# A change to a kernel

A Trainium2 kernel in raw Bass. Each change is traced through the code before it is run; then its result is given, and at the end why.

## The inputs

From the reference program:

~~~python
kernel_name = 'mk_decoder_preln_d1_seqx_r8_495d3c'
~~~

The reference program's inputs, by name, type and shape:

~~~text
x: float32 [4, 256, 256]
ctx_512: float32 [4, 256, 64]
L0_attn_Wqkv: float32 [768, 256]
L0_attn_Wout: float32 [256, 256]
L0_xattn_Wq: float32 [64, 64]
L0_xattn_Wk: float32 [64, 64]
L0_xattn_gamma_raw: float32 []
L0_ffn_gate_w: float32 [256, 64]
L0_ffn_bias: float32 [64]
L0_ffn_w_gate: float32 [64, 256, 96]
L0_ffn_w_up: float32 [64, 256, 96]
L0_ffn_w_down: float32 [64, 96, 256]
L0_ffn_ws_gate: float32 [256, 96]
L0_ffn_ws_up: float32 [256, 96]
L0_ffn_ws_down: float32 [96, 256]
~~~

## The kernel

This version passes the check below. Parts that the changes do not touch are left out, as marked.

~~~python
from contextlib import ExitStack
import numpy as np
import concourse.bass as bass
from concourse import mybir
F32 = mybir.dt.float32
BF16 = mybir.dt.bfloat16
I32 = mybir.dt.int32
ALU = mybir.AluOpType
ACT = mybir.ActivationFunctionType
AX = mybir.AxisListType.X
P = 128
B, S, E = 4, 256, 256
T = B * S
NT = T // P
TPB = S // P
H, D = 16, 16
# ... lines 17 to 19 left out
NE, KE, FF = 64, 6, 96
NG, KG = 8, 4
CAP = 2 * (2 * 128 * KE // NE)
CP = 64
SCALE = 2.5
NP = NE // 2
EPG = 8
PPG = EPG // 2
NSM = NE // EPG
# ... lines 29 to 41 stand in the diff
NEG = -1e30
TERMS_Q = (0, 0, 0, 1, 1, 2)
TERMS_K = (0, 1, 2, 0, 1, 0)
KT = len(TERMS_Q) * D
HPC = P // D
# ... lines 47 to 55 left out
S_UNITS = [("S", 0, 0), ("S", 0, 1), ("S", 1, 0), ("S", 1, 1), ("S", 1, 2), ("S", 1, 3)]
T_UNITS = [("T", 1, 0), ("T", 0, 0), ("T", 0, 1), ("T", 1, 1), ("T", 0, 2), ("T", 0, 3)]
# ... lines 58 to 61 left out
NORMS = []
# ... lines 63 to 77 left out
AREAS["gen"] += [("pos", NG2 - 1)]
AREAS["proj"] += [("sd", 1)]
# ... lines 80 to 86 stand in the diff
        def sb(name, shape, dt=F32):
            return ctx.enter_context(nc.sbuf_tensor(name, shape, dt))
        def pb(name, shape):
            return ctx.enter_context(nc.psum_tensor(name, shape, F32))
        def sem(name):
            return ctx.enter_context(nc.semaphore(name))
        res = sb("res", [P, NT, E])
        rows = sb("rows", [P, NT, ROW])
        x3 = rows[:, :, 0:E]
        meta = rows[:, :, E:ROW].rearrange("p t (e v) -> p t e v", v=2)
        x3T = sb("x3T", [P, 2, T])
        adj = sb("adj", [P, NT, S])
        ring = sb("ring", [P, RA, 2, 2, 2, FF])
        ring_dn = sb("ring_dn", [P, RA, 2, E])
        identf = sb("identf", [P, P])
        identb = sb("identb", [P, P], BF16)
        tri = sb("tri", [P, P], BF16)
        ones = sb("ones", [P, P], BF16)
# ... lines 105 to 110 left out
        keep = sb("keep", [P, 4, NE])
        mv = sb("mv", [P, 3, TPB, 2])
        st6 = sb("st6", [P, TPB, 6])
        rstd = sb("rstd", [P, 3, TPB])
        srs = sb("srs", [P, TPB])
        gam = sb("gam", [P, 4])
# ... lines 117 to 123 stand in the diff
            n = int(np.prod(shape))
            words = n if dt != BF16 else (n + 1) // 2
            a = arena[:, at[phase]:at[phase] + words]
            at[phase] += words
            if dt != F32:
                a = a.bitcast(dt)
            names = "abcde"[:len(shape)]
            if len(shape) > 1:
                a = a.rearrange(f"p ({' '.join(names)}) -> p {' '.join(names)}",
                                **{k: v for k, v in zip(names[1:], shape[1:])})
            return a
        AT = "attention"
        wqkv = cut(AT, 2, 3 * E)
        cosb = cut(AT, S)
        sinb = cut(AT, S)
        xn = cut(AT, 2, TPB, E)
# ... lines 140 to 151 stand in the diff
        kst = [cut(AT, H, S, dt=BF16), kst1, late[:, 1]]
        vaug = cut(AT, 3, TPB, H, 32)
# ... lines 154 to 157 left out
        prob = cut(AT, 6, 1024)
        oT = cut(AT, 4, S)
        otok = cut(AT, TPB, E)
        onT = cut(AT, 2, S)
        rec = cut(AT, TPB, H)
        mix = otok
# ... lines 164 to 168 left out
        MO = "moe"
# ... lines 170 to 184 left out
        selb = cut(MO, 2 * NT - 1, NE, dt=BF16)
        wsel = cut(MO, NT, NE)
        wsum = cut(MO, NT)
        kept = cut(MO, NT, NE)
        goal = cut(MO, NT, NE)
# ... lines 190 to 210 stand in the diff
        fin = cut(MO, NZ, E)
        unit = pb("unit", [P, 2, 1024])
        proj = pb("proj", [P, 1024])
        gen = pb("gen", [P, 512])
        outp = pb("outp", [P, 512])
# ... lines 216 to 222 stand in the diff
        z_zeroed = sem("z_zeroed")
        ring_in = [sem(f"ring_in{i}") for i in range(RP)]
        slots_in = [sem(f"slots_in{i}") for i in range(NX)]
# ... lines 226 to 229 left out
        full = {a: sem(f"{a}_full") for a in AREAS}
        free = {"gen": sem("gen_free"), "proj": sem("proj_free"), "out": sem("out_free"),
                "unit": [sem("unit_free0"), sem("unit_free1")]}
# ... lines 233 to 244 stand in the diff
        index_ready = sem("index_ready")
        xt_full, xt_free, gu_full, act_ready, hid_ready, ht_full, ht_free, y_full, y_free = (
            sem(n) for n in ("xt_full", "xt_free", "gu_full", "act_ready", "hid_ready", "ht_full", "ht_free",
                             "y_full", "y_free"))
        fin_ready = sem("fin_ready")
        def filled(eng, area, name):
            eng.wait_ge(full[area], nth(area, name) + 1)
        def emptied(eng, area, name):
            n = nth(area, name)
            if area == "unit":
                eng.wait_ge(free["unit"][n % 2], n // 2 + 1)
            else:
                eng.wait_ge(free[area], n + 1)
        def unit_free(name):
            return free["unit"][nth("unit", name) % 2]
        def unit_at(name):
# ... lines 261 to 270 stand in the diff
        @block.sync
        def _(sp):
# ... lines 273 to 284 left out
            sp.dma_start(wsgu[:, :, :], ws_gu.rearrange("(c p) n -> p c n", p=P)).then_inc(moe_in, 16)
            sp.dma_start(wsdn[:, :], ws_dn).then_inc(moe_in, 16)
            sp.dma_start(biasb[:, :], bias.to_broadcast((P, NE))).then_inc(moe_in, 16)
# ... lines 288 to 320 stand in the diff
                        zv = z_dram.rearrange("(t p k) n -> t p k n", p=P, k=8)
                        for t in range(NT):
# ... lines 323 to 328 stand in the diff
                    ring_fill(p)
            def slots(g):
                if g >= NX:
                    sp.wait_ge(xt_full, PPG * (g - NX + 1))
                    sp.wait_ge(index_ready, g - NX + 1)
# ... lines 334 to 349 stand in the diff
            ov = out.rearrange("(t p) e -> t p e", p=P)
            def rows_in(i):
                t, cols = PIECES[i]
# ... lines 353 to 363 left out
        def _(pe):
# ... lines 365 to 420 left out
            def t_unit(b, key):
                _, kt, u = key
                claim("unit", (key, b))
                w = S - kt * P
                for j in range(1024 // w):
# ... lines 426 to 437 stand in the diff
                for j in range(4):
                    mm(outp[32 * j:32 * j + 32, c0:c0 + S], vaug[:, b % 3, 0, 4 * hg + j, :],
# ... lines 440 to 455 left out
            def units(n):
                def step(b):
# ... lines 458 to 464 stand in the diff
                        s_unit(b, S_UNITS[n])
                    if b >= 1 and n >= 3:
                        pv(b - 1, n - 3)
                return step
            def last_outputs(b):
# ... lines 470 to 531 left out
            def positions(n):
# ... lines 533 to 538 left out
                for j in range(t1):
                    last = mm(gen[:, t0 * NE:t1 * NE], ones[:, :] if j else tri[:, :], sf[:, (NT - 1 - j + t0) * NE:(NT - 1 - j + t1) * NE], start=(j == 0), stop=(j == t1 - 1))
# ... lines 541 to 551 stand in the diff
                    pe.wait_ge(xt_free, p - 1)
                for c in range(2):
# ... lines 554 to 559 stand in the diff
                    pe.wait_ge(hid_ready, p - 1)
# ... lines 561 to 565 left out
            def hidden(p):
# ... lines 567 to 569 left out
                nc.tensor.transpose(outp[0:FF, 0:P], hid[:, p % 2, :], identf[:, :]).then_inc(ht_full, 1)
            def down(p):
                pe.wait_ge(ht_free, p + 1)
# ... lines 573 to 580 stand in the diff
                   "D1a": adjacency_turned, "D1b": heads_by_token, "D1d": heads_by_dim, "D1e": project_out,
                   "D3a": transpose_x3, "D3b": router, "Sa": shared_in, "Sc": shared_out, "P": positions, **{f"U{n}": units(n) for n in range(6)}}
# ... lines 583 to 606 left out
        def _(sc):
            steps = [0]
            act_fn = nc.scalar.activation
            def link(ins):
                steps[0] += 1
                ins.then_inc(act_step, 1)
                sc.wait_ge(act_step, steps[0])
# ... lines 614 to 616 left out
            def similarity():
                sc.wait_ge(gamma_in, 16)
                act_fn(gam[:, 1:2], gam[:, 0:1], ACT.Sigmoid).then_inc(gamma_sig, 1)
                for u in range(2):
                    filled(sc, "unit", ("sim", u))
# ... lines 622 to 646 stand in the diff
                    filled(sc, "proj", ("otok", b - 1))
                nc.scalar.copy(oT[:, 2 * half:2 * half + 2, :].rearrange("p g s -> p (g s)"), outp[:, :]).then_inc(free["out"], 1)
            def exponentials(n):
                def step(m):
                    if m == 0:
                        return
                    b = m - 1
                    key = T_UNITS[n]
                    filled(sc, "unit", (key, b))
                    if b == 0 and n == 0:
                        filled(sc, "unit", ("sim", 1))
                    if b >= 1 and n == 0:
                        filled(sc, "out", (1, b - 1))
                    act_fn(prob[:, n, :], unit_at((key, b)), ACT.Exp, scale=D ** -0.5).then_inc(unit_free((key, b)), 1)
                    if n == 5:
                        head_outputs(b, 0)
                return step
            def last_outputs(m):
                if m >= 1:
                    head_outputs(m - 1, 1)
            def output_dims(b):
# ... lines 668 to 673 stand in the diff
                filled(sc, "gen", ("lg", b))
                nc.scalar.copy(logit[:, TPB * b:TPB * b + TPB, :], gen[:, 0:TPB * NE].rearrange("p (t e) -> p t e", t=TPB)).then_inc(free["gen"], 1)
            def scores(n):
# ... lines 677 to 681 left out
                act_fn(score[:, tiles, :], logit[:, tiles, :], ACT.Sigmoid).then_inc(score_ready, 1)
            def shared_silu(n):
# ... lines 684 to 696 stand in the diff
                    sc.wait_ge(gu_full, q + 1)
                    if q >= 2:
                        sc.wait_ge(hid_ready, q - 1)
# ... lines 700 to 708 left out
        def _(gp):
            steps = [0]
            def link(ins):
                steps[0] += 1
                ins.then_inc(pool_step, 1)
                gp.wait_ge(pool_step, steps[0])
            pool = nc.gpsimd
            link(pool.memset(cexp[:, 0:1], -0.5))
            link(pool.memset(identf[:, :], 0.0))
            pool.affine_select(out=identf[:, :], in_=identf[:, :], compare_op=ALU.not_equal, fill=1.0,
# ... lines 719 to 739 stand in the diff
                    end = pool.affine_select(out=sel, in_=sel, compare_op=ALU.not_equal, fill=1.0, base=-16 * j,
                                             pattern=[[-1, H], [0, P]], channel_multiplier=1)
                    if j < 2:
                        link(end)
                end.then_inc(const_ready, 1)
# ... lines 745 to 755 stand in the diff
                link(pool.memset(tri[:, :], 1.0))
                link(pool.affine_select(out=tri[:, :], in_=tri[:, :], compare_op=ALU.is_ge, fill=0.0, base=-1,
                                        pattern=[[1, P]], channel_multiplier=-1))
                link(pool.memset(ones[:, :], 1.0))
# ... lines 760 to 767 stand in the diff
                    return
                gp.wait_ge(shuffled, b)
                pool.tensor_tensor(qks, qks, sinb.unsqueeze(1).broadcast_to((P, 4, S)), ALU.mult).then_inc(sin_done, 1)
            def rope_sum(b):
                if b >= 1:
                    gp.wait_ge(sin_done, b + 1)
                    emptied(gp, "proj", ("qk", b))
                    pool.tensor_tensor(qkc, qkc, qks, ALU.add).then_inc(roped, 1)
# ... lines 776 to 809 stand in the diff
                link(pool.memset(epick, 3 * NEG))
                link(pool.memset(cand[:, :, NE:], 3 * NEG))
                pool.memset(selb[:, 0:NT - 1, :], 0.0).then_inc(pick_ready, 1)
            placements = [(t, k) for t in range(NT) for k in range(KE)]
            def place_rows(n):
                if n and len(placements) == NT * KE:
                    gp.wait_ge(blank_out, 16)
                for _ in range(min(n, len(placements))):
                    t, k = placements.pop(0)
                    gp.wait_ge(place_ready, [t0 <= t < t1 for t0, t1 in GROUPS].index(True) + 1)
# ... lines 820 to 840 stand in the diff
                pool.indirect_dma_start(out=z_dram, out_offset=bass.IndirectOffsetOnAxis(ap=rowi[:, p:p + 1], axis=0),
# ... lines 842 to 847 left out
        def _(ve):
            steps = [0]
            v = nc.vector
            def mark(ins):
                steps[0] += 1
                ins.then_inc(dve_step, 1)
                return steps[0]
            def need(n):
                ve.wait_ge(dve_step, n)
            def link(ins):
                need(mark(ins))
            def adjacency():
                rounds = (TOPA - 1) // 8
                col = (TOPA - 1) % 8
                for t in range(0, NT, 2):
                    ve.wait_ge(sim_ready, t // 4 + 1)
                    last = [0, 0]
                    for r in range(rounds + 1):
# ... lines 866 to 870 left out
                        for i in range(2):
                            if r < rounds:
# ... lines 873 to 879 stand in the diff
                        if i == 0:
                            end = mark(ins)
                    ins.then_inc(adj_row, 1)
# ... lines 883 to 889 left out
            def fill(n):
                for _ in range(n):
                    at_tile[0] = max(at_tile[0], next(filler))
            def stats(kind, b, src):
                k = int(kind[2]) - 1
# ... lines 895 to 932 stand in the diff
                if b >= 1:
                    ve.wait_ge(part2, b)
                pv = proj[:, :].rearrange("p (m s) -> p m s", m=4)
                ins = v.stream_shuffle(qks.rearrange("p m s -> p (m s)"), proj[:, :], [i ^ HPC for i in range(32)])
# ... lines 937 to 940 left out
                v.tensor_tensor(qkc, pv, cosb.unsqueeze(1).broadcast_to((P, 4, S)), ALU.mult).then_inc(free["proj"], 1)
# ... lines 942 to 944 left out
            def rope_sum(b):
# ... lines 946 to 949 left out
                v.tensor_tensor(qkc, qkc, qks, ALU.add).then_inc(roped, 1)
# ... lines 951 to 961 stand in the diff
                    if b >= 2:
                        filled(ve, "unit", (T_UNITS[-1], b - 2))
                    v.tensor_copy(nmT, genb[:, 0:S]).then_inc(free["gen"], 1)
            def maxima(i):
                def step(b):
                    if b == B:
                        return
                    key = S_UNITS[i]
                    _, t, u = key
                    n = P * (t + 1)
                    c = 1024 // n
                    filled(ve, "unit", (key, b))
                    v.tensor_reduce(nmax[:, t, c * u:c * u + c], unit_at((key, b)).rearrange("p (h k) -> p h k", k=n), axis=AX,
                                    op=ALU.max, negate=True).then_inc(unit_free((key, b)), 1)
                return step
# ... lines 977 to 989 left out
                v.tensor_tensor(adj_of(b), adj_of(b), gen[:, :].rearrange("p (t e) -> p t e", t=TPB), ALU.add).then_inc(free["gen"], 1)
# ... lines 991 to 998 left out
            def attention_residual(b):
                filled(ve, "gen", ("att", b))
                v.tensor_tensor(rows_of(b), rows_of(b), gen[:, :].rearrange("p (t e) -> p t e", t=TPB), ALU.add).then_inc(free["gen"], 1)
# ... lines 1002 to 1021 stand in the diff
                done = mark(v.tensor_tensor(sbias[:, ts], score[:, ts], biasb[:, :].unsqueeze(1).broadcast_to((P, nt, NE)), ALU.add))
# ... lines 1023 to 1103 left out
                v.tensor_tensor_scan(fl(rank[:, ts]), fl(keep[:, 0:nt, :]), fl(kept[:, ts]), 0.0, ALU.mult, ALU.add).then_inc(free["gen"], 1)
# ... lines 1105 to 1130 left out
                v.tensor_tensor(r, r, of, ALU.add).then_inc(free["proj"] if n else unit_free(("sd", 0)), 1)
            def slot_meta(g):
                ve.wait_ge(slots_in[g % NX], 32 * (g // NX + 1))
                if g == 0:
                    ve.wait_ge(moe_pads, 1)
# ... lines 1136 to 1149 stand in the diff
                if stage == "G":
                    route_some(b)
# ... lines 1152 to 1160 left out
            for p in range(NP + 3):
                if p < NP:
# ... lines 1163 to 1169 stand in the diff
                    if q >= 2:
                        ve.wait_ge(ht_full, q - 1)
                    v.tensor_tensor(hid[:, q % 2, :], act[:, q % 2, :], unit[:, 1, (q % 2) * 512 + FF:(q % 2) * 512 + 2 * FF], ALU.mult).then_inc(hid_ready, 1)
# ... lines 1173 to 1180 left out
            shared_add(1)
            for i, (t, cols) in enumerate(PIECES):
# ... lines 1183 to 1190 stand in the diff
    ang = np.concatenate([ang, ang], axis=-1).T
    sign = np.where(np.arange(D) % 2 == 0, -1.0, 1.0).astype(np.float32)[:, None]
    cos, sin = np.cos(ang).astype(np.float32), (np.sin(ang) * sign).astype(np.float32)
    return np.repeat(cos, HPC, axis=0), np.repeat(sin, HPC, axis=0)
# ... lines 1195 to 1204 left out
    ins = {
        "x": a(x).reshape(T, E),
        "cosT": cos, "sinT": sin,
        "ctxT": a(ctx_512).reshape(T, DC).T,
        "wxT": _np.stack([a(L0_xattn_Wq).T, a(L0_xattn_Wk).T]),
        "wqkvT": _np.concatenate([w.reshape(HPC, 2, D, E).transpose(1, 2, 0, 3).reshape(E, E) for w in wqk] + [a(L0_attn_Wqkv)[2 * E:]]).T,
# ... lines 1211 to 1229 left out
~~~

## The check

Each version is built for the chip and then run in the instruction-level simulator with its race detector on. The run must end, and the outputs must be finite and agree with the reference within bounds. A version can fail by a data race, a semaphore race, a deadlock, NaN or inf, wrong values, a read of memory that it has not written, or a refusal by the build. The simulator fills memory that was never written with NaN and refuses most reads of bytes that still belong to an earlier tile.

## Change 1, to the kernel above

~~~diff
--- before.py
+++ after.py
@@ -29,13 +29,13 @@
 GROUPS = ((0, 4), (4, 6), (6, 8))
 NG2 = len(GROUPS)
 RA = 8
-RP = 16
+RP = 22
 ROW = 3 * E // 2
 SLOTS = NE * CAP
 FAR = 16384
 NX = 4
 NY = 8
-NZ = 4
+NZ = 8
 PIECES = [(t, slice(0, E)) for t in range(NT - 1)] + [(NT - 1, slice(0, E // 2)), (NT - 1, slice(E // 2, E))]
 WARM = 14
 EPS = 1e-5
@@ -80,7 +80,6 @@
 def nth(area, name):
     return AREAS[area].index(name)
 def decoder_kernel(nc, x, cosT, sinT, ctxT, wxT, wqkvT, woT, gamma, gate_w, bias, w_gu, w_dn, ws_gu, ws_dn, out):
-    qk_dram = nc.dram_tensor("qk_parts", [B, 2, 3, P, TPB * S], BF16, kind="Internal").ap()
     slot_dram = nc.dram_tensor("slot_rows", [SLOTS, ROW], F32, kind="Internal").ap()
     z_dram = nc.dram_tensor("expert_rows", [T * 8, E], F32, kind="Internal").ap()
     with ExitStack() as ctx:
@@ -117,7 +116,10 @@
         blank = sb("blank", [P, ROW])
         zero = blank[:, 0:E]
         cexp = sb("cexp", [P, 2])
-        ARENA = 31680
+        shift = sb("shift", [P, 3, TPB])
+        grow = sb("grow", [P, TPB])
+        nmean = sb("nmean", [P, TPB])
+        ARENA = 31744
         arena = sb("arena", [P, ARENA])
         at = {"attention": 0, "moe": 0}
         def cut(phase, *shape, dt=F32):
@@ -140,12 +142,13 @@
         xnT = cut(AT, 2, 2, S)
         qkc = cut(AT, 4, S)
         qks = cut(AT, 4, S)
-        parts = cut(AT, 3, 4, S, dt=BF16)
+        parts = [cut(AT, 3, 4, S, dt=BF16),
+                 ring_dn[:, RA - 6:].rearrange("p r e n -> p (r e n)")[:, 0:6 * S].bitcast(BF16).rearrange("p (j a s) -> p j a s", j=3, a=4)]
         qst1, kst1 = cut(AT, H, S, dt=BF16), cut(AT, H, S, dt=BF16)
         simS = cut(AT, NT, S)
         work = cut(AT, 2, S)
         wo = cut(AT, 2, E)
-        masks = cut(AT, P, dt=BF16)
+        masks, masksT = cut(AT, P, dt=BF16), cut(AT, P, dt=BF16)
         sel = cut(AT, H, P, dt=BF16)
         late = ring[:, RA - 6:].rearrange("p r e c g f -> p (r e c g f)")[:, 0:H * S].bitcast(BF16).rearrange("p (a h s) -> p a h s", a=2, h=H)
         qst = [cut(AT, H, S, dt=BF16), qst1, late[:, 0]]
@@ -190,21 +193,20 @@
         rank = cut(MO, NT, NE)
         top8 = cut(MO, NT, 8)
         place = cut(MO, NT, 8, dt=I32)
-        assert at["moe"] <= 7680
+        assert at[MO] <= 7680
+        xg = arena[:, 0:NX * PPG * ROW].rearrange("p (x q w) -> p x q w", x=NX, q=PPG)
+        at[MO] = NX * PPG * ROW + PPG * (ROW + 4)
+        base = at[MO]
+        ring2 = cut(MO, RP - RA, 2 * 2 * 2 * FF + 2 * E)
         hsh = cut(MO, T)
         ssh = cut(MO, T)
         rowi = cut(MO, NP, dt=I32)
         wslot = cut(MO, NP)
-        xg = cut(MO, NX, PPG, ROW)
-        xg_flat = arena[:, at[MO] - NX * PPG * ROW:at[MO] + PPG * (ROW + 4)]
         xgT = cut(MO, 2, 2, P)
         act = cut(MO, 2, FF)
         hid = cut(MO, 2, FF)
         hidT = cut(MO, 2, P)
         yrow = cut(MO, NY, E)
-        base = at[MO]
-        ring2 = cut(MO, RP - RA, 2, 2, 2 * FF)
-        ring2_dn = cut(MO, RP - RA, 2, E)
         assert at[MO] <= ARENA
         at[MO] = base
         zin = cut(MO, NZ, KE, E)
@@ -216,7 +218,6 @@
         genb = gen[:, :].bitcast(BF16)
         x_in = [sem(f"x_in{b}") for b in range(B)]
         ctx_in, gamma_in, rope_in, wqkv_in, wo_in, moe_in = (sem(n) for n in ("ctx_in", "gamma_in", "rope_in", "wqkv_in", "wo_in", "moe_in"))
-        parts_out = [[sem(f"parts_out{b}_{j}") for j in range(3)] for b in range(B)]
         stack_in = [sem(f"stack_in{b}") for b in range(B)]
         blank_out = sem("blank_out")
         placed = [sem(f"placed{k}") for k in range(KE)]
@@ -233,12 +234,11 @@
         ident_ready, pads_ready, const_ready, order_ready, pick_ready, moe_pads = (
             sem(n) for n in ("ident_ready", "pads_ready", "const_ready", "order_ready", "pick_ready", "moe_pads"))
         zero_ready = sem("zero_ready")
-        gamma_sig = sem("gamma_sig")
-        var_ready, rstd_ready = sem("var_ready"), sem("rstd_ready")
+        gamma_sig, gamma_ready, vaug_ready = sem("gamma_sig"), sem("gamma_ready"), sem("vaug_ready")
+        var_ready, norm_ready, spread_ready = sem("var_ready"), sem("norm_ready"), sem("spread_ready")
         xn_ready, shuffled, sin_done, roped, part0, rest_ready, part1, part2 = (
             sem(n) for n in ("xn_ready", "shuffled", "sin_done", "roped", "part0", "rest_ready", "part1", "part2"))
-        shift_ready, prob_ready, sim_ready, adj_half, adj_row = (
-            sem(n) for n in ("shift_ready", "prob_ready", "sim_ready", "adj_half", "adj_row"))
+        shift_ready, sim_ready, adj_row = (sem(n) for n in ("shift_ready", "sim_ready", "adj_row"))
         x3_ready = sem("x3_ready")
         score_ready, sel_ready, place_ready = sem("score_ready"), sem("sel_ready"), sem("place_ready")
         sh_act = sem("sh_act")
@@ -261,10 +261,12 @@
             return unit[:, nth("unit", name) % 2, :]
         def gate_up_weights(p):
             s = p % RP
-            return ring[:, s].rearrange("p e c g f -> p e c (g f)") if s < RA else ring2[:, s - RA]
+            if s < RA:
+                return ring[:, s].rearrange("p e c g f -> p e c (g f)")
+            return ring2[:, s - RA, 0:8 * FF].rearrange("p (e c n) -> p e c n", e=2, c=2)
         def down_weights(p):
             s = p % RP
-            return ring_dn[:, s] if s < RA else ring2_dn[:, s - RA]
+            return ring_dn[:, s] if s < RA else ring2[:, s - RA, 8 * FF:].rearrange("p (e n) -> p e n", e=2)
         def probs_at(key):
             return prob[:, T_UNITS.index(key), :]
         block = ctx.enter_context(nc.Block())
@@ -288,33 +290,21 @@
             def ring_fill(p):
                 sp.dma_start(gate_up_weights(p).rearrange("p e c n -> p (e c n)"), w_gu[p]).then_inc(ring_in[p % RP], 16)
                 sp.dma_start(down_weights(p)[0:FF].rearrange("p e n -> p (e n)"), w_dn[p]).then_inc(ring_in[p % RP], 16)
-            def store(b, j):
+            def stack(b, j):
                 sp.wait_ge((part0, part1, part2)[j], b + 1)
-                sp.dma_start(qk_dram[b, :, j].rearrange("a p n -> p a n"), parts[:, j].rearrange("p (a c) s -> p a (c s)", a=2)).then_inc(parts_out[b][j], 16)
-            def load(b, newest):
-                sp.wait_ge(parts_out[b][newest], 16)
                 for a, dst, terms in ((0, qst, TERMS_Q), (1, kst, TERMS_K)):
-                    for n, m in ((0, 3), (3, 2), (5, 1)):
-                        if max(terms[n:n + m]) != newest:
-                            continue
-                        to = dst[b % 3][n * D:(n + m) * D].rearrange("p h s -> p (h s)")
-                        src = qk_dram[b, a].rearrange("j (d h) n -> (j d) (h n)", d=D)
-                        if m > 1 and terms[n] == terms[n + 1]:
-                            src = src[terms[n] * D:(terms[n] + 1) * D].unsqueeze(0).broadcast_to((m, D, H * S))
-                        else:
-                            src = src[terms[n] * D:(terms[n] + m) * D]
-                        sp.dma_start(to, src).then_inc(stack_in[b], 16)
-            later = {("A2d", 1): range(0, 1), ("A2d", 2): range(1, RA - 6), ("D3a", 1): range(RA - 6, RA), ("D3a", 3): range(RA, RP)}
+                    src = parts[b % 2][:, j, 2 * a:2 * a + 2, :].rearrange("p c s -> p (c s)")
+                    for n, term in enumerate(terms):
+                        if term == j:
+                            to = dst[b % 3][n * D:(n + 1) * D].rearrange("p (g c) s -> p g (c s)", c=2)
+                            sp.dma_start(to, src).then_inc(stack_in[b], 16)
+            later = {("A2d", 1): range(0, 1), ("A2d", 2): range(1, RA - 6), ("D3a", 1): range(RA - 6, RA + 5), ("D3a", 3): range(RA + 5, RP)}
             for stage, b in STEPS:
                 if stage == "A2d":
                     if b >= 3:
                         filled(sp, "unit", (T_UNITS[-1], b - 3))
-                    store(b, 0)
-                    store(b, 1)
-                    load(b, 0)
-                    store(b, 2)
-                    load(b, 1)
-                    load(b, 2)
+                    for j in range(3):
+                        stack(b, j)
                     if b == B - 1:
                         sp.wait_ge(zero_ready, 1)
                         sp.dma_start(slot_dram.rearrange("(a p) w -> p a w", p=P), blank[:, :].unsqueeze(1).broadcast_to((P, SLOTS // P, ROW))).then_inc(blank_out, 16)
@@ -323,6 +313,7 @@
                             sp.dma_start(zv[t, :, 0:KE, :], zero[:, :].unsqueeze(1).broadcast_to((P, KE, E))).then_inc(z_zeroed, 16)
                 if (stage, b) == ("D3a", 1):
                     filled(sp, "unit", (T_UNITS[-1], 2))
+                    sp.wait_ge(adj_row, B)
                 if (stage, b) == ("D3a", B - 1):
                     filled(sp, "gen", ("att", B - 1))
                 for p in later.get((stage, b), ()):
@@ -334,16 +325,16 @@
                 for e in range(2):
                     src = slot_dram[g * EPG * CAP:(g + 1) * EPG * CAP].rearrange("(q e s) w -> e s q w", e=2, s=CAP)[e]
                     sp.dma_start(xg[CP * e:CP * e + CAP, g % NX], src).then_inc(slots_in[g % NX], 16)
-            sp.wait_ge(moe_pads, 1)
             for k in range(KE):
                 sp.wait_ge(placed[k], 16 * NT)
             for g in range(NX):
                 slots(g)
-            for p in range(RP, NP):
-                sp.wait_ge(y_full, p - RP + 1)
-                ring_fill(p)
-                if p % PPG == 0 and p // PPG < NSM:
-                    slots(p // PPG)
+            for p in range(NP):
+                if p % PPG == PPG - 1 and p // PPG + NX < NSM:
+                    slots(p // PPG + NX)
+                if p + RP < NP:
+                    sp.wait_ge(y_full, p + 1)
+                    ring_fill(p + RP)
             for s in range(NY):
                 sp.wait_ge(scattered[s], 16 * (NP // NY))
             zv = z_dram.rearrange("(t p k) n -> t p k n", p=P, k=8)
@@ -426,12 +417,13 @@
                     h = 1024 // w * u + j
                     area = unit_at((key, b))[:, j * w:(j + 1) * w]
                     mm(area, kst[b % 3][0:KT, h, kt * P:(kt + 1) * P], qst[b % 3][0:KT, h, kt * P:S], start=True, stop=False)
+                    mm(area[:, 0:P], identb[:, :], masksT, start=False, stop=False)
                     last = mm(area, sel[:, h, :], nmT[:, kt * P:S], start=False, stop=True)
                 last.then_inc(full["unit"], 1)
             def pv(b, hg):
                 key0, key1 = ("T", 0, hg), ("T", 1, hg // 2)
-                order = T_UNITS
-                pe.wait_ge(prob_ready, 6 * b + max(order.index(key0), order.index(key1)) + 1)
+                emptied(pe, "unit", (key0, b))
+                emptied(pe, "unit", (key1, b))
                 if hg % 2 == 0:
                     claim("out", (hg // 2, b))
                 c0 = (hg % 2) * S
@@ -458,7 +450,7 @@
                     if n == 0 and b >= 1:
                         emptied(pe, "gen", ("mT", b - 1))
                     if n == 0 and b < B:
-                        pe.wait_ge(stack_in[b], 16 * 6)
+                        pe.wait_ge(stack_in[b], 16 * 2 * len(TERMS_Q))
                     if b >= 1:
                         t_unit(b - 1, T_UNITS[n])
                     if b < B:
@@ -541,11 +533,9 @@
                 last.then_inc(full["gen"], 1)
             def keep_clock(n):
                 for _ in range(n):
-                    mm(proj[:, 0:448], ones[:, :], selb.rearrange("p t e -> p (t e)")[:, 0:448], start=True, stop=True)
+                    mm(proj[:, 0:384], ones[:, :], ones[:, :].unsqueeze(1).broadcast_to((P, 3, P)), start=True, stop=True)
             def tokens_in(p):
                 g, q = divmod(p, PPG)
-                if p == 0:
-                    pe.wait_ge(moe_pads, 1)
                 if q == 0:
                     pe.wait_ge(slots_in[g % NX], 32 * (g // NX + 1))
                 if p >= 2:
@@ -554,6 +544,8 @@
                     last = nc.tensor.transpose(unit[:, 0, (p % 2) * 512 + c * P:(p % 2) * 512 + (c + 1) * P], xg[:, g % NX, q, c * P:(c + 1) * P], identf[:, :])
                 last.then_inc(xt_full, 1)
             def gate_up(p):
+                if p == 0:
+                    pe.wait_ge(moe_pads, 1)
                 pe.wait_ge(xt_free, p + 1)
                 pe.wait_ge(ring_in[p % RP], 32 * (p // RP + 1))
                 if p >= 2:
@@ -573,8 +565,8 @@
                 if p >= 2:
                     pe.wait_ge(y_free, p - 1)
                 for e in range(2):
-                    last = mm(proj[CP * e:CP * e + CP, (p % 2) * 512:(p % 2) * 512 + E], hidT[:, p % 2, CP * e:CP * (e + 1)],
-                              down_weights(p)[:, e, :], start=True, stop=True, tile_position=(0, CP * e))
+                    last = mm(proj[CP * e:CP * e + CP, (p % 2) * 512:(p % 2) * 512 + E], hidT[0:FF, p % 2, CP * e:CP * (e + 1)],
+                              down_weights(p)[0:FF, e, :], start=True, stop=True, tile_position=(0, CP * e))
                 last.then_inc(y_full, 1)
             run = {"X0": lambda b: context_projection(0), "X1": lambda b: context_projection(1), "X2": lambda b: similarity(),
                    "A1b": transpose_norm, "A1c": project_qk, "A1d": project_v, "MT": shifts_turned, "ME": last_outputs,
@@ -622,25 +614,45 @@
                     nc.scalar.copy(simS[:, 4 * u:4 * u + 4, :].rearrange("p t s -> p (t s)"), unit[:, u, :]).then_inc(sim_ready, 1)
                     act_fn(adj[:, 4 * u:4 * u + 4, :].rearrange("p t s -> p (t s)"), unit[:, u, :], ACT.Sigmoid,
                            scale=1.0 / (HC * (DC // HC) ** 0.5)).then_inc(free["unit"][u], 1)
+            def spread(dst, src, kind, b):
+                k = int(kind[2]) - 1
+                sc.wait_ge(norm_ready, NORMS.index((kind, b)) + 1)
+                for t in range(TPB):
+                    ins = act_fn(dst[:, t, :], src[:, t, :], ACT.Identity, bias=shift[:, k, t:t + 1], scale=rstd[:, k, t:t + 1])
+                return ins
+            def rows_of(b):
+                return res[:, TPB * b:TPB * b + TPB, :]
+            def norm1(b):
+                if b >= 2:
+                    filled(sc, "gen", ("xnT", b - 2))
+                spread(xn[:, b % 2], rows_of(b), "ln1", b).then_inc(xn_ready, 1)
+            def mixing(b):
+                if b == 0:
+                    sc.wait_ge(gamma_ready, 1)
+                sc.wait_ge(norm_ready, NORMS.index(("ln2", b)) + 1)
+                for t in range(TPB):
+                    ins = act_fn(mix[:, t, :], adj[:, TPB * b + t, :], ACT.Identity, bias=shift[:, 1, t:t + 1], scale=gam[:, 3:4])
+                ins.then_inc(spread_ready, 1)
+            def moe_input(b):
+                spread(x3[:, TPB * b:TPB * b + TPB, :], rows_of(b), "ln3", b).then_inc(x3_ready, 1)
             def norm_dims(b):
                 filled(sc, "gen", ("xnT", b))
                 nc.scalar.copy(xnT[:, b % 2].rearrange("p c s -> p (c s)"), gen[:, :]).then_inc(free["gen"], 1)
             def values(b):
                 filled(sc, "gen", ("v", b))
                 if b == 0:
-                    sc.wait_ge(pads_ready, 2)
+                    sc.wait_ge(vaug_ready, 1)
                 if b >= 3:
                     filled(sc, "out", (1, b - 3))
                 nc.scalar.copy(vaug[:, b % 3, :, :, 0:D], gen[:, :].rearrange("p (t h d) -> p t h d", t=TPB, h=H)).then_inc(free["gen"], 1)
             def first_part(b):
                 sc.wait_ge(roped, b + 1)
-                if b >= 1:
-                    for j in range(3):
-                        sc.wait_ge(parts_out[b - 1][j], 16)
-                nc.scalar.copy(parts[:, 0], qkc).then_inc(part0, 1)
+                if b >= 2:
+                    sc.wait_ge(stack_in[b - 2], 16 * 2 * len(TERMS_Q))
+                nc.scalar.copy(parts[b % 2][:, 0], qkc).then_inc(part0, 1)
             def second_part(b):
                 sc.wait_ge(rest_ready, b + 1)
-                nc.scalar.copy(parts[:, 1], qkc).then_inc(part1, 1)
+                nc.scalar.copy(parts[b % 2][:, 1], qkc).then_inc(part1, 1)
             def head_outputs(b, half):
                 filled(sc, "out", (half, b))
                 if b >= 1:
@@ -668,6 +680,7 @@
                 filled(sc, "gen", ("onT", b))
                 nc.scalar.copy(onT.rearrange("p c s -> p (c s)"), gen[:, :]).then_inc(free["gen"], 1)
             def x3_dims(b):
+                moe_input(b)
                 filled(sc, "gen", ("x3T", b))
                 nc.scalar.copy(x3T[:, :, b * S:(b + 1) * S], gen[:, :].rearrange("p (c s) -> p c s", c=2)).then_inc(free["gen"], 1)
             def logits(b):
@@ -684,13 +697,12 @@
                 filled(sc, "unit", ("sg", n))
                 act_fn(ssh[0:FF, n * 512:(n + 1) * 512], unit_at(("sg", n))[0:FF, 0:512], ACT.Silu).then_inc(sh_act, 1)
             run = {"X0": lambda b: copy_ctx("QT", cq), "X1": lambda b: copy_ctx("KT", ck), "X2": lambda b: similarity(),
-                   "A1b": norm_dims, "A1d": values, "A2b": first_part, "A2d": second_part, "ME": last_outputs,
+                   "A1a": norm1, "D2": mixing, "A1b": norm_dims, "A1d": values, "A2b": first_part, "A2d": second_part, "ME": last_outputs,
                    "D1d": output_dims, "D3a": x3_dims, "D3b": logits, "R": scores, "Sa": shared_silu, **{f"U{n}": exponentials(n) for n in range(6)}}
             for stage, b in STEPS:
                 if stage in run:
                     run[stage](b)
             shared_silu(1)
-            sc.wait_ge(moe_pads, 1)
             for p in range(NP + 3):
                 if 0 <= p - 1 < NP:
                     q = p - 1
@@ -719,21 +731,30 @@
                                base=0, pattern=[[-1, P]], channel_multiplier=1).then_inc(ident_ready, 1)
             gp.wait_ge(ident_ready, 1)
             def inverse_root(kind, b):
-                gp.wait_ge(var_ready, NORMS.index((kind, b)) + 1)
-                if NORMS.index((kind, b)):
-                    gp.wait_ge(rstd_ready, NORMS.index((kind, b)))
+                n = NORMS.index((kind, b))
                 k = int(kind[2]) - 1
+                gp.wait_ge(var_ready, n + 1)
+                if b >= 1:
+                    gp.wait_ge({"ln1": xn_ready, "ln2": spread_ready, "ln3": x3_ready}[kind], b)
+                pool.tensor_scalar(nmean[:, :], mv[:, k, :, 0], -1.0, None, ALU.mult)
                 link(pool.tensor_scalar(srs[:, :], mv[:, k, :, 1], EPS, None, ALU.add))
-                end = pool.tensor_tensor(rstd[:, k, :], srs[:, :], cexp[:, 0:1].broadcast_to((P, TPB)), ALU.pow)
+                link(pool.tensor_tensor(rstd[:, k, :], srs[:, :], cexp[:, 0:1].broadcast_to((P, TPB)), ALU.pow))
                 if kind == "ln2":
-                    link(end)
-                    end = pool.tensor_scalar(rstd[:, k, :], rstd[:, k, :], gam[:, 2:3], None, ALU.mult)
-                end.then_inc(rstd_ready, 1)
+                    link(pool.tensor_scalar(rstd[:, k, :], rstd[:, k, :], gam[:, 2:3], None, ALU.mult))
+                    link(pool.tensor_scalar(grow[:, :], rstd[:, k, :], 1.0, None, ALU.add))
+                pool.tensor_tensor(shift[:, k, :], nmean[:, :], rstd[:, k, :], ALU.mult).then_inc(norm_ready, 1)
+                gp.wait_ge(norm_ready, n + 1)
             def constants():
+                link(pool.memset(vaug.rearrange("p a t h d -> p (a t h d)"), 0.0))
+                pool.memset(vaug[:, :, :, :, D:D + 1].rearrange("p a t h o -> p (a t h) o"), 1.0).then_inc(vaug_ready, 1)
+                gp.wait_ge(vaug_ready, 1)
                 link(pool.tensor_copy(identb[:, :], identf[:, :]))
                 link(pool.memset(masks, 0.0))
                 link(pool.affine_select(out=masks, in_=masks, compare_op=ALU.is_ge, fill=NEG, base=0,
                                         pattern=[[-1, P]], channel_multiplier=1))
+                link(pool.memset(masksT, 0.0))
+                link(pool.affine_select(out=masksT, in_=masksT, compare_op=ALU.is_ge, fill=NEG, base=0,
+                                        pattern=[[1, P]], channel_multiplier=-1))
                 link(pool.memset(nmp, 0.0))
                 link(pool.memset(sel, 0.0))
                 for j in range(3):
@@ -745,11 +766,8 @@
             def gamma_constants():
                 gp.wait_ge(gamma_sig, 1)
                 link(pool.tensor_scalar(gam[:, 2:3], gam[:, 1:2], -1.0, 1.0, ALU.mult, ALU.add))
-                link(pool.tensor_scalar(gam[:, 3:4], gam[:, 1:2], 0.5, None, ALU.mult))
-                for u in range(2):
-                    emptied(gp, "unit", ("sim", u))
-                    half = adj[:, 4 * u:4 * u + 4, :].rearrange("p t s -> p (t s)")
-                    pool.tensor_scalar(half, half, gam[:, 3:4], None, ALU.mult).then_inc(adj_half, 1)
+                pool.tensor_scalar(gam[:, 3:4], gam[:, 1:2], 0.5, None, ALU.mult).then_inc(gamma_ready, 1)
+                gp.wait_ge(gamma_ready, 1)
                 link(pool.memset(blank[:, :], 0.0))
                 pool.memset(blank[:, E:ROW].rearrange("p (e v) -> p e v", v=2)[:, :, 1], float(FAR)).then_inc(zero_ready, 1)
             def moe_constants():
@@ -760,8 +778,7 @@
                 link(pool.iota(ebase[:, :], pattern=[[-CAP, NE]], base=FAR, channel_multiplier=0, allow_small_or_imprecise_dtypes=True))
                 link(pool.iota(tok8[:, :], pattern=[[8 * P, NT]], base=-1, channel_multiplier=8, allow_small_or_imprecise_dtypes=True))
                 link(pool.memset(keep[:, :, :], 1.0))
-                link(pool.memset(keep[:, :, 0:1], 0.0))
-                pool.memset(ring_dn[FF:P].rearrange("p a e n -> p (a e n)"), 0.0).then_inc(order_ready, 1)
+                pool.memset(keep[:, :, 0:1], 0.0).then_inc(order_ready, 1)
                 gp.wait_ge(order_ready, 1)
             def times_sin(b):
                 if b == 0:
@@ -776,34 +793,18 @@
             def first_rest(b):
                 if b >= 1:
                     gp.wait_ge(part0, b + 1)
-                    pool.tensor_tensor(qkc, qkc, parts[:, 0], ALU.subtract).then_inc(rest_ready, 1)
+                    pool.tensor_tensor(qkc, qkc, parts[b % 2][:, 0], ALU.subtract).then_inc(rest_ready, 1)
             def third_part(b):
                 if b >= 1:
                     gp.wait_ge(part1, b + 1)
-                    pool.tensor_tensor(parts[:, 2], qkc, parts[:, 1], ALU.subtract).then_inc(part2, 1)
+                    pool.tensor_tensor(parts[b % 2][:, 2], qkc, parts[b % 2][:, 1], ALU.subtract).then_inc(part2, 1)
                 if b == 1:
                     gamma_constants()
                 if b == 2:
                     moe_constants()
-            def norm1(b):
-                inverse_root("ln1", b)
-                if b == 0:
-                    constants()
-            def causal(n):
-                def step(m):
-                    if m == 0:
-                        return
-                    key = T_UNITS[n]
-                    emptied(gp, "unit", (key, m - 1))
-                    w = S - key[1] * P
-                    v = prob[:, n, :].rearrange("p (h q) -> p h q", q=w)[:, :, 0:P]
-                    pool.affine_select(out=v, in_=v, compare_op=ALU.is_ge, fill=0.0, base=0,
-                                       pattern=[[0, 1024 // w], [1, P]], channel_multiplier=-1).then_inc(prob_ready, 1)
-                return step
             def routing_constants(_):
                 filled(gp, "gen", ("v", B - 1))
-                for j in range(3):
-                    gp.wait_ge(parts_out[B - 1][j], 16)
+                gp.wait_ge(stack_in[B - 1], 16 * 2 * len(TERMS_Q))
                 filled(gp, "unit", (T_UNITS[-1], 1))
                 link(pool.memset(gsum, NEG))
                 link(pool.memset(gpick, NEG))
@@ -820,21 +821,19 @@
                     pool.indirect_dma_start(out=slot_dram, out_offset=bass.IndirectOffsetOnAxis(ap=place[:, t, k:k + 1], axis=0),
                                             in_=rows[:, t, :], in_offset=None, bounds_check=SLOTS - 1,
                                             oob_is_err=False).then_inc(placed[k], 16)
-            run = {"V": routing_constants, "Z": place_rows, "A1a": norm1, "A2a": times_sin, "A2b": rope_sum, "A2c": first_rest, "A2d": third_part,
-                   "D1e": lambda b: inverse_root("ln2", b), "D2": lambda b: inverse_root("ln3", b), **{f"U{n}": causal(n) for n in range(6)}}
+            run = {"V": routing_constants, "Z": place_rows, "A1a": lambda b: inverse_root("ln1", b), "A2a": times_sin, "A2b": rope_sum, "A2c": first_rest, "A2d": third_part,
+                   "D1e": lambda b: inverse_root("ln2", b), "D2": lambda b: inverse_root("ln3", b)}
             for stage, b in STEPS:
+                if (stage, b) == ("A1b", 0):
+                    constants()
                 if stage in run:
                     run[stage](b)
             place_rows(NT * KE - TPB * KE - (NT * KE - len(placements)))
             gp.wait_ge(x3_ready, B)
-            emptied(gp, "gen", ("onT", B - 1))
             filled(gp, "gen", ("att", B - 1))
-            link(pool.memset(hidT, 0.0))
+            link(pool.memset(xgT, 0.0))
             link(pool.memset(rowi, FAR))
-            link(pool.memset(wslot, 0.0))
-            link(pool.memset(ring2_dn[FF:P].rearrange("p a e n -> p (a e n)"), 0.0))
-            link(pool.memset(xg[32:64, :, :, 0:E], 0.0))
-            pool.memset(xg[96:128, :, :, 0:E], 0.0).then_inc(moe_pads, 1)
+            pool.memset(wslot, 0.0).then_inc(moe_pads, 1)
             place_rows(TPB * KE)
             def scatter(p):
                 gp.wait_ge(y_free, p + 1)
@@ -873,7 +872,7 @@
                                 need(last[i])
                                 last[i] = mark(v.match_replace(work[:, i, :], best[:, i, :], simS[:, t + i, :] if r == 0 else work[:, i, :], NEG))
                                 yield t
-                    ve.wait_ge(adj_half, t // 4 + 1)
+                    emptied(ve, "unit", ("sim", t // 4))
                     for i in range(2):
                         need(last[i])
                         ins = v.scalar_tensor_tensor(adj[:, t + i, :], simS[:, t + i, :], best[:, i, col:col + 1], adj[:, t + i, :], ALU.is_ge, ALU.mult)
@@ -895,38 +894,25 @@
                 if NORMS.index((kind, b)):
                     ve.wait_ge(var_ready, NORMS.index((kind, b)))
                 ends = [mark(v.bn_stats(st6[:, t, :], src[:, t, :])) for t in range(TPB)]
+                if kind == "ln1" and b:
+                    ve.wait_ge(xn_ready, b)
+                if kind == "ln3" and b:
+                    ve.wait_ge(x3_ready, b)
                 for t in range(TPB):
                     need(ends[t])
                     ins = v.bn_aggr(mv[:, k, t, :], st6[:, t, :])
                 ins.then_inc(var_ready, 1)
-            def normalise(dst, src, kind, b):
-                k = int(kind[2]) - 1
-                ve.wait_ge(rstd_ready, NORMS.index((kind, b)) + 1)
-                for t in range(TPB):
-                    ins = v.tensor_scalar(dst[:, t, :], src[:, t, :], mv[:, k, t, 0:1], rstd[:, k, t:t + 1], ALU.subtract, ALU.mult)
-                return ins
             def pads():
                 v.memset(ctxs[DC:P, :], 0.0)
                 v.memset(wx[DC:P, :, :], 0.0)
                 v.memset(wx[0:DC, :, DC:P], 0.0).then_inc(pads_ready, 1)
-            def value_pads():
-                link(v.memset(vaug.rearrange("p a t h d -> p (a t h d)"), 0.0))
-                v.memset(vaug[:, :, :, :, D:D + 1].rearrange("p a t h o -> p (a t h) o"), 1.0).then_inc(pads_ready, 1)
             def rows_of(b):
                 return res[:, TPB * b:TPB * b + TPB, :]
             def adj_of(b):
                 return adj[:, TPB * b:TPB * b + TPB, :]
             def norm1_stats(b):
                 ve.wait_ge(x_in[b], 16)
-                if b >= 1:
-                    ve.wait_ge(xn_ready, b)
                 stats("ln1", b, rows_of(b))
-            def norm1(b):
-                if b >= 2:
-                    filled(ve, "gen", ("xnT", b - 2))
-                normalise(xn[:, b % 2], rows_of(b), "ln1", b).then_inc(xn_ready, 1)
-                if b == 0:
-                    value_pads()
             def rope_products(b):
                 filled(ve, "proj", ("qk", b))
                 ve.wait_ge(rope_in, 32)
@@ -951,11 +937,11 @@
             def first_rest(b):
                 if b == 0:
                     ve.wait_ge(part0, 1)
-                    v.tensor_tensor(qkc, qkc, parts[:, 0], ALU.subtract).then_inc(rest_ready, 1)
+                    v.tensor_tensor(qkc, qkc, parts[0][:, 0], ALU.subtract).then_inc(rest_ready, 1)
             def third_part(b):
                 if b == 0:
                     ve.wait_ge(part1, 1)
-                    v.tensor_tensor(parts[:, 2], qkc, parts[:, 1], ALU.subtract).then_inc(part2, 1)
+                    v.tensor_tensor(parts[0][:, 2], qkc, parts[0][:, 1], ALU.subtract).then_inc(part2, 1)
             def shifts_turned(b):
                 if b >= 1:
                     filled(ve, "gen", ("mT", b - 1))
@@ -1002,20 +988,20 @@
                 emptied(ve, "gen", ("att", b))
                 stats("ln2", b, rows_of(b))
             def mixing(b):
-                link(normalise(mix, rows_of(b), "ln2", b))
-                link(v.tensor_tensor(mix, mix, adj_of(b), ALU.add))
-                link(v.tensor_tensor(rows_of(b), rows_of(b), mix, ALU.add))
+                ve.wait_ge(norm_ready, NORMS.index(("ln2", b)) + 1)
+                ve.wait_ge(spread_ready, b + 1)
+                for t in range(TPB):
+                    r = res[:, TPB * b + t, :]
+                    end = mark(v.scalar_tensor_tensor(r, r, grow[:, t:t + 1], mix[:, t, :], ALU.mult, ALU.add))
+                need(end)
                 stats("ln3", b, rows_of(b))
-            def moe_input(b):
-                normalise(x3[:, TPB * b:TPB * b + TPB, :], rows_of(b), "ln3", b).then_inc(x3_ready, 1)
             def routing(n):
                 t0, t1 = GROUPS[n]
                 nt = t1 - t0
                 ts = slice(t0, t1)
                 gs = slice(t0 * NG, t1 * NG)
                 if n == 0:
-                    for j in range(3):
-                        ve.wait_ge(parts_out[B - 1][j], 16)
+                    ve.wait_ge(stack_in[B - 1], 16 * 2 * len(TERMS_Q))
                     filled(ve, "gen", ("v", B - 1))
                     ve.wait_ge(pick_ready, 1)
                 ve.wait_ge(score_ready, n + 1)
@@ -1136,14 +1122,14 @@
                 cols = slice(PPG * g, PPG * (g + 1))
                 for e in range(2):
                     first = (g % NX) * PPG * ROW + E + 2 * (EPG * g + e)
-                    some = xg_flat[CP * e:CP * e + CAP, first:first + PPG * (ROW + 4)].rearrange("p (q w) -> p q w", q=PPG)
+                    some = arena[CP * e:CP * e + CAP, first:first + PPG * (ROW + 4)].rearrange("p (q w) -> p q w", q=PPG)
                     v.tensor_copy(wslot[CP * e:CP * e + CAP, cols], some[:, :, 0])
                     ins = v.tensor_copy(rowi[CP * e:CP * e + CAP, cols], some[:, :, 1])
                 ins.then_inc(index_ready, 1)
             pads()
-            run = {"A1a": norm1_stats, "A1b": norm1, "A2a": rope_products, "A2b": rope_sum, "A2c": first_rest, "A2d": third_part,
+            run = {"A1a": norm1_stats, "A2a": rope_products, "A2b": rope_sum, "A2c": first_rest, "A2d": third_part,
                    "MT": shifts_turned, "MS": shift_parts, "D1a": add_transposed, "D1c": head_average, "D1e": attention_residual,
-                   "D2": mixing, "D3a": moe_input, "R": route_next, "Sb": shared_hidden, "Sd": shared_add, **{f"U{n}": maxima(n) for n in range(6)}}
+                   "D2": mixing, "R": route_next, "Sb": shared_hidden, "Sd": shared_add, **{f"U{n}": maxima(n) for n in range(6)}}
             for stage, b in STEPS:
                 if stage == "F":
                     fill(b)
@@ -1163,7 +1149,10 @@
                     ve.wait_ge(xt_full, p + 1)
                     if p >= 2:
                         ve.wait_ge(gu_full, p - 1)
-                    v.tensor_copy(xgT[:, p % 2], unit[:, 0, (p % 2) * 512:(p % 2) * 512 + E].rearrange("p (c s) -> p c s", c=2)).then_inc(xt_free, 1)
+                    if p == 0:
+                        ve.wait_ge(moe_pads, 1)
+                    v.tensor_copy(xgT[:, p % 2].rearrange("p c (e s) -> p (c e) s", e=2)[:, :, 0:CAP],
+                                  unit[:, 0, (p % 2) * 512:(p % 2) * 512 + E].rearrange("p (a s) -> p a s", a=4)[:, :, 0:CAP]).then_inc(xt_free, 1)
                 if 0 <= p - 1 < NP:
                     q = p - 1
                     ve.wait_ge(act_ready, q + 1)
@@ -1183,8 +1172,13 @@
                 ve.wait_ge(z_in[i % NZ], 16 * (i // NZ + 1))
                 if i >= NZ:
                     ve.wait_ge(out_done[i % NZ], 16 * (i // NZ))
-                link(v.reduce_sum(fin[:, i % NZ, cols], zin[:, i % NZ, :, cols].rearrange("p k e -> p e k"), axis=AX))
-                v.tensor_tensor(fin[:, i % NZ, cols], fin[:, i % NZ, cols], res[:, t, cols], ALU.add).then_inc(fin_ready, 1)
+                z = zin[:, i % NZ]
+                half = mark(v.tensor_tensor(z[:, 0:3, cols], z[:, 0:3, cols], z[:, 3:6, cols], ALU.add))
+                need(half)
+                pair = mark(v.tensor_tensor(z[:, 0, cols], z[:, 0, cols], z[:, 1, cols], ALU.add))
+                rest = mark(v.tensor_tensor(z[:, 2, cols], z[:, 2, cols], res[:, t, cols], ALU.add))
+                need(rest)
+                v.tensor_tensor(fin[:, i % NZ, cols], z[:, 0, cols], z[:, 2, cols], ALU.add).then_inc(fin_ready, 1)
 def rope_tables():
     inv = 1.0 / np.float32(10000.0) ** (np.arange(0, D, 2, dtype=np.float32) / np.float32(D))
     ang = np.outer(np.arange(S, dtype=np.float32), inv.astype(np.float32)).astype(np.float32)
~~~

### Trace

1. The diff, in order.
- RP 16→22 and NZ 4→8; `qk_dram` goes; `shift`, `grow`, `nmean` are new; ARENA grows by 64 words.
- `parts` becomes two buffers, the second inside `ring_dn`; `masksT` is new.
- MoE layout: `xg` lies over arena words 0:6144, and `ring2`, `hsh`, `ssh` and others move.
- Semaphores: `parts_out`, `rstd_ready`, `prob_ready`, `adj_half` go; `gamma_ready`, `vaug_ready`, `norm_ready`, `spread_ready` come.
- SP: direct `stack` DMAs, earlier ring fills, new refill loop.
- PE: mask matmul in `t_unit`, new `pv` waits, `keep_clock` operand, K=96 in `down`.
- ScalarE takes over normalising; GpSimd loses `causal` and several pads; VectorE gets new mixing, `xgT` copy and final sum.

2. Space. Attention gains only `masksT`, 128 bf16 = 64 words, matching ARENA. MoE: 6144 + 4·388 = 7696; ring2 14·1280 gives 25616; hsh 26640; ssh 27664; rowi and wslot 27728; xgT 28240; act and hid 28624; hidT 28880; yrow 30928, below 31744. The `zin`/`fin` overlay ends at 7696 + 12288 + 2048 = 22032, inside ring2. Printed SBUF tensors total 52208 words = 208832 bytes, against about 212992 usable by the Trainium skill's SBUF page. Growth is 296 bytes before padding. Lines 105 to 110 are left out, so the full total cannot be formed.

3. Stacks. `src` is [128, 512] and `to` is [16, 8, 512]. Host weights order columns as (c, d, hpc), so partition d·8+g maps to row d, heads 2g+c. The destination `(g c)` agrees. Each j issues one DMA per matching term: 3+2+1 = 6 per operand, 12 in all, 192 increments. PE waits `16 * 2 * len(TERMS_Q)` = 192, the full total, as the DMA page requires. Reuse of `parts[b % 2]` waits for `stack_in[b - 2]` at 192.

4. Is `parts[1]` overwritten by ring fills? It is ring_dn slots 2 to 4, live for b=1 and 3. Early fills take slots 0 and 1. Slots 2 to 12 wait for `(T_UNITS[-1], 2)`, issued in U5 with b=3, after PE waited `stack_in[3]` in U0. That covers batch 3. The old `ring_dn[FF:P]` memset is gone, and `down` now reads only `0:FF`.

5. Ring2 slots 0 to 4 reach 7696:14096, over qst1, kst1, simS and part of work. Batch 1 stacks are finished by that T unit. simS and work need `adj_row` at B=4; adjacency increments once for t=0,2,4,6, exactly four. No later SP work is visible behind adjacency, so this wait makes no cycle. Later slots wait for `att` of batch 3, after PE's last use of wo, sel, vaug and prob.

6. hsh and ssh now lie at 25616:27664, inside prob, where before they lay over qst1. Could shared unit 0 run while batch 3 probabilities live there? `Sa`, `Sb` positions are in STEPS, which is left out. Nothing printed shows that overlap; this remains an open uncertainty.

7. Causal masking. `masksT` keeps q−k ≥ 0 and fills NEG elsewhere. Area rows are k, and its first 128 columns are the diagonal block, so `mm(area[:, 0:P], identb[:, :], masksT, start=False, stop=False)` masks q<k before Exp. Bits were set by the preceding start=True matmul over that area. `pv` waits on `emptied` for both keys, which Exp increments, so removed `prob_ready` is replaced. At hg=2 keys are indices 3 and 4, already issued at n=5.

8. Normalisation. GpSimd writes rstd and shift = −mean·rstd, then `norm_ready`. ScalarE computes rstd·x+shift. For b≥1 GpSimd waits on xn, spread or x3 completion before reusing row k. `nmean` reuse is closed by the final `norm_ready` wait. `grow` is read by VectorE before it issues the ln3 statistics, and ln2 of the next batch waits for later `var_ready`. VectorE's reuse of mv for ln1 and ln3 has explicit waits; for ln2 its earlier `norm_ready` wait covers it.

9. Mixing algebra: r·(1+rstd) + adj·0.5σ + shift, where rstd and shift already include 1−σ. This equals the old sum with adj no longer prescaled. `mix` aliases otok; ScalarE waited for `onT` in D1d, so PE has finished reading it, and VectorE waits `spread_ready`. adjacency's former `adj_half` becomes `emptied` on `sim`, incremented by the sigmoid that writes adj.

10. `vaug`: GpSimd memsets, then `vaug_ready`, which ScalarE waits for at b=0. The removed `pads_ready` second increment had its printed waiter changed too.

11. xg pad partitions. Slot loads write 48 of each 64 partitions, and the pad memset is gone. Does the transpose read unwritten bytes? Words 0:6144 are exactly wqkv 1536, cosb and sinb 512, xn, xnT, qkc and qks 1024 each, all written on 128 partitions earlier. Pad tokens become columns 48:64, and the new copy takes only `0:CAP`. The rest of xgT is zero from the memset, ordered by VectorE's `moe_pads` wait. Thus pad outputs remain zero and their rowi remains FAR.

12. xg overlays routing buffers. SP waits every `placed[k]` at 128 before loading, so placement reads are over. `keep_clock` no longer reads selb; its rhs has 3·128 = 384 columns, matching proj. Metadata reads reach at most 4608+1164+383 = 6155 by loose bound; actual g=7 first is 4990, plus 3·388+1 = 6155, and 4608+3·384+383 = 6143 is the row end.

13. Step 12's figure needs correcting: for g=7, e=1, the index is E+2·57 = 370, so first = 4978; plus 1164+1 gives 6143, the last xg word. The read stays inside.

14. Refills. p=0 waits y_full 1 and fills 22; p=3 first issues slots(4), with xt_full 4 and index_ready 1; p=9 fills 31; p=15 issues slots(7) at xt_full 16. Pairs 0 to 21 are resident, so no wait depends on a later fill. ring_in waits 32, then 64.

15. `moe_pads`: PE waits before `gate_up(0)`, so ScalarE's act writes follow through `gu_full`. `down` reads `hidT[0:FF]` and weights `[0:FF]`, both contracting 96 rows, as the stack matmul already does. Final sum: z0+z3, z1+z4, z2+z5, then pair, rest and fin; `need(rest)` follows both in VectorE's queue, covering all six rows.

16. Forecast: no printed line gives a failure. The riskiest new access is PE reading the xg pads, closed by the earlier full writes and the `0:CAP` copy. The hsh/ssh placement and tight SBUF total are the remaining doubts. A pass is expected.

Verdict before the run: it passes the check (chance of passing: 70 in 100).

### Result

The version passed the check.

## Why change 1 passed

A near version failed with a data race:

~~~text
PsumBankConflict: PSUM bank conflict (core 0): DVE READ(unit) and the earlier PE WRITE(unit) both use PSUM bank 0, partitions 0-31, and nothing orders them: the earlier instruction is PE instruction #1015 and engine DVE is only synchronized with PE instructions through #1012.
Prior Instruction I-1514 :  PE Matmult out=[dt.float32@unit_set+192:[[2048, 128], [1, 48]]] in=[dt.float32@identf_set:[[128, 48], [1, 48]], dt.float32@arena_set+512:[[31744, 48], [1, 128]]] start_tensor_calc=True stop_tensor_calc=True is_transpose=True tile_size=(64, 128) tile_position=(0, 0) 
[cut]
~~~

From that version to this one:

~~~diff
--- before.py
+++ after.py
@@ -330,9 +330,10 @@
             for g in range(NX):
                 slots(g)
-            for p in range(RP, NP):
-                sp.wait_ge(y_full, p - RP + 1)
-                ring_fill(p)
-                if p % PPG == 0 and p // PPG < NSM:
-                    slots(p // PPG)
+            for p in range(NP):
+                if p % PPG == PPG - 1 and p // PPG + NX < NSM:
+                    slots(p // PPG + NX)
+                if p + RP < NP:
+                    sp.wait_ge(y_full, p + 1)
+                    ring_fill(p + RP)
             for s in range(NY):
                 sp.wait_ge(scattered[s], 16 * (NP // NY))
@@ -541,8 +542,5 @@
                     pe.wait_ge(xt_free, p - 1)
                 for c in range(2):
-                    for e in range(2):
-                        at0 = e * 512 + (p % 2) * 2 * CP + c * CP
-                        own = slice(CP * e, CP * e + CAP)
-                        last = nc.tensor.transpose(unit[:, 0, at0:at0 + CAP], xg[own, g % NX, q, c * P:(c + 1) * P], identf[own, own])
+                    last = nc.tensor.transpose(unit[:, 0, (p % 2) * 512 + c * P:(p % 2) * 512 + (c + 1) * P], xg[:, g % NX, q, c * P:(c + 1) * P], identf[:, :])
                 last.then_inc(xt_full, 1)
             def gate_up(p):
@@ -1154,6 +1152,6 @@
                     if p == 0:
                         ve.wait_ge(moe_pads, 1)
-                    v.tensor_copy(xgT[:, p % 2].rearrange("p c (e s) -> p e c s", e=2)[:, :, :, 0:CAP],
-                                  unit[:, 0, :].rearrange("p (e j c s) -> p e j c s", e=2, j=4, c=2)[:, :, p % 2, :, 0:CAP]).then_inc(xt_free, 1)
+                    v.tensor_copy(xgT[:, p % 2].rearrange("p c (e s) -> p (c e) s", e=2)[:, :, 0:CAP],
+                                  unit[:, 0, (p % 2) * 512:(p % 2) * 512 + E].rearrange("p (a s) -> p a s", a=4)[:, :, 0:CAP]).then_inc(xt_free, 1)
                 if 0 <= p - 1 < NP:
                     q = p - 1
~~~

The place that could most easily have broken is the token hand-over between PE and VectorE. PE runs one pair ahead: of VectorE's copies, `tokens_in(p)` waits only for `pe.wait_ge(xt_free, p - 1)`, meaning that copy p-2 is done. Transposes of p may therefore run while VectorE copies p-1. They stay apart because both use offset `(p % 2) * 512`: 512 fp32 is 2 KiB, one PSUM bank, so successive pairs alternate banks. The transpose line is unchanged by this change; the rewritten copy keeps its parity offset.

The near version used `at0 = e * 512 + (p % 2) * 2 * CP + c * CP`, which selects the bank by e and puts both parities into each bank. The message's write `unit_set+192` is e=0, odd p, c=1 (128+64). Its input `arena_set+512` is q=1, c=1 (384+128), so likely pair 1. The unordered read is likely the copy of pair 0. With four transposes per pair, #1012 would be pair 0's last and #1015 pair 1's third.

The deciding rule, in the message and on the Trainium skill's PSUM page, is that two engines may not use one bank and quadrant unordered, whatever the addresses.

On a chip. No chip run of this version is shown, and a pass in the simulator leaves that open.

The trace in hindsight. The forecast was right, but by an incomplete route: step 11 followed the transpose and the `0:CAP` copy for data only, and no step compared PSUM banks. Step 16 named the xg pads as riskiest; the near run shows the token banks.

Step 12's "actual g=7 first is 4990" is false: 4608+370 = 4978, ending at 6143, as step 13 corrected.

Step 6's "before they lay over qst1" rests on left-out lines: the old start of `hsh` cannot be formed. Its "inside prob" can be bounded: the printed attention cuts before `prob` take 23168 words, and those from `prob` to `rec` take 8224, so if the cuts run on in order the left-out ones have at most 352 of the 31744 words, and `prob` covers 25616:27664. Step 5's claim of no cycle rests partly on unseen order. Step 2's full SBUF total was left open. The pass settles the space and deadlock doubts, and for the simulator the `hsh`/`ssh` overlay.

To carry over. When a change rewrites a PSUM copy or the layout of a double-buffered PSUM area, work out the bank of each parity on both the writer and the reader, since disjoint columns in one bank do not keep two engines apart.
